# A change to a kernel

A Trainium2 kernel in raw Bass. Each change is traced through the code before it is run; then its result is given, and at the end why.

## The inputs

The reference program's inputs, by name, type and shape:

~~~text
L0_attn_x: float32 [4, 256, 256]
L0_attn_Wq: float32 [256, 256]
L0_attn_Wk: float32 [256, 128]
L0_attn_Wv: float32 [256, 128]
L0_attn_Wo: float32 [256, 256]
L0_attn_lam_q1: float32 [8]
L0_attn_lam_k1: float32 [8]
L0_attn_lam_q2: float32 [8]
L0_attn_lam_k2: float32 [8]
L0_attn_g: float32 [16]
L0_ffn_router_w: float32 [8, 256]
L0_ffn_gate_up_proj: float32 [8, 256, 1024]
L0_ffn_down_proj: float32 [8, 512, 256]
L0_ffn_shared_gate_w: float32 [256, 512]
L0_ffn_shared_up_w: float32 [256, 512]
L0_ffn_shared_down_w: float32 [512, 256]
~~~

## The kernel

This version passes the check below. Parts that the changes do not touch are left out, as marked.

~~~python
from contextlib import ExitStack
import math
import concourse.bass as bass
from concourse import mybir
ALU = mybir.AluOpType
ACT = mybir.ActivationFunctionType
AX_X = mybir.AxisListType.X
F32 = mybir.dt.float32
F32R = mybir.dt.float32r
BF16 = mybir.dt.bfloat16
I32 = mybir.dt.int32
U32 = mybir.dt.uint32
P = 128
BATCH, SEQ, DIM = 4, 256, 256
TILES = BATCH * SEQ // P
HALVES = SEQ // P
KC = DIM // P
EXPERTS, INNER = 8, 512
# ... lines 19 to 23 left out
HEADS, KV_HEADS = 16, 8
QSUB, KSUB = 2 * HEADS, 2 * KV_HEADS
HD = DIM // HEADS // 2
VD = 2 * HD
SLOT = 32
GROUPS = QSUB // 4
# ... lines 30 to 44 stand in the diff
                 down, sh_gate, sh_up, sh_down, ident_in, tables_in, rope_in, out):
    x_rows = x_in.rearrange("b (i p) d -> (b i p) d", p=P)
    out_rows = out.rearrange("b (i p) d -> (b i p) d", p=P)
    with ExitStack() as ctx:
        def sb(name, shape, dt=F32):
            return ctx.enter_context(nc.sbuf_tensor(name, shape, dt))
        def sem(name):
            return ctx.enter_context(nc.semaphore(name))
# ... lines 53 to 57 left out
        ident = sb("ident", [P, P])
        tables = sb("tables", [P, 4, P], BF16)
        ident_b, mask_ts, mask_st, before = (tables[:, n, :] for n in range(4))
        ones_b = sb("ones_b", [P, P], BF16)
        rope = sb("rope", [P, HALVES, 2, HD])
        iota8 = sb("iota8", [P, EXPERTS])
# ... lines 64 to 70 stand in the diff
        lam_e = sb("lam_e", [P, 2])
        neg_lam = sb("neg_lam", [P, 1])
        g_col = sb("g_col", [P, 1])
        x_res = sb("x_res", [P, TILES, DIM])
        xn = sb("xn", [P, TILES, DIM])
        moved = sb("moved", [P, TILES, DIM])
# ... lines 77 to 80 left out
        xn_t = sb("xn_t", [P, TILES, KC, P])
# ... lines 82 to 101 left out
        work = sb("work", [P, 4, INNER])
        act_g, hid = work[:, 0, :], work[:, 1, :]
        hid_t = work[:, 2, :].rearrange("p (c t) -> p c t", t=P)
        y_tile = sb("y_tile", [P, DIM])
        past = work[:, 3, 0:P].rearrange("p (t e) -> p t e", e=EXPERTS)
        place = work[:, 3, P:P + TILES * EXPERTS].rearrange("p (t e) -> p t e", e=EXPERTS)
# ... lines 108 to 132 stand in the diff
        B_TURN = (B_HT, B_XT)
        B_MISC, B_O = 6, 7
# ... lines 135 to 153 stand in the diff
        s_wex = sem("expert_weights_loaded")
        s_watt = sem("attention_weights_loaded")
        s_tables = sem("tables_ready")
        s_const = sem("pool_constants")
# ... lines 158 to 167 left out
        s_turned = sem("turned_tiles_copied")
# ... lines 169 to 182 stand in the diff
        s_bscore = sem("column_scores_done")
        s_exp = sem("exp_done")
# ... lines 185 to 197 stand in the diff
        names = ("xn_stored", "logits_done", "top_ready", "score_ready", "onehot_ready", "ranks_done",
# ... lines 199 to 202 left out
        class Chain:
            def __init__(self, eng, s, base=0, passed=None):
                self.eng, self.s, self.base, self.passed, self.n = eng, s, base, passed, 0
            def step(self, ins):
                self.n += 1
                ins.then_inc(self.s, 1)
                self.eng.wait_ge(self.s, self.base + self.n)
                if self.passed is not None:
# ... lines 211 to 216 stand in the diff
                                  max_val=TILES + ROUTED_MAX - less)
        @block.sync
        def _(sp):
            for j in range(TILES):
                sp.dma_start(x_res[:, j, :], x_rows[j * P:(j + 1) * P, :]).then_inc(s_x, 16)
            sp.dma_start(ident[:], ident_in).then_inc(s_small, 16)
            sp.dma_start(work[:, 0, :], tables_in.rearrange("p n m -> p (n m)")).then_inc(s_small, 16)
            sp.dma_start(w_rt[:], router_t.rearrange("(c p) e -> p c e", p=P)).then_inc(s_small, 16)
            sp.dma_start(rope[:], rope_in.rearrange("(i p) a d -> p i a d", p=P)).then_inc(s_small, 16)
            for n, v in enumerate((lam_q1, lam_k1, lam_q2, lam_k2)):
                sp.dma_start(lam_in[:, n, :], v.rearrange("(a d) -> a d", a=1).to_broadcast([P, HD]))\
                    .then_inc(s_small, 16)
            for h in range(P // VD):
                sp.dma_start(g_col[h * VD:(h + 1) * VD, :], g.rearrange("(d a) -> d a", a=1))\
                    .then_inc(s_small, 16)
# ... lines 232 to 236 left out
            for k in range(2):
# ... lines 238 to 252 left out
                routed, last = tile_count(sp, TILES), tile_count(sp, TILES + 1)
# ... lines 254 to 266 left out
            with sp.Fori(0, TILES) as j:
                sp.wait_ge(s_res, 2 * TILES + j + 1)
                sp.dma_start(out_rows[bass.ds(j * P, P), :], one(x_res, j)).then_inc(s_out, 16)
            sp.wait_ge(s_out, 16 * TILES)
        @block.gpsimd
        def _(pool):
            chain = Chain(pool, s_pool)
            pool.memset(zero_row[:], 0.0).then_inc(s_const, 1)
            pool.memset(ones_b[:], 1.0).then_inc(s_const, 1)
            pool.memset(ones8[:], 1.0).then_inc(s_const, 1)
            pool.memset(minus_half[:], -0.5).then_inc(s_const, 1)
            pool.iota(iota8[:], [[1, EXPERTS]], base=-EXPERTS, channel_multiplier=0,
                      allow_small_or_imprecise_dtypes=True).then_inc(s_const, 1)
            pool.iota(steps[:], [[1, ROUTED_MAX + 1]], base=0, channel_multiplier=0,
                      allow_small_or_imprecise_dtypes=True).then_inc(s_const, 1)
            pool.iota(steps_128[:], [[P, TILES]], base=0, channel_multiplier=0,
                      allow_small_or_imprecise_dtypes=True).then_inc(s_const, 1)
# ... lines 284 to 297 stand in the diff
                pool.sem_inc(s_passed, 1)
            def rstds(n):
                pool.wait_ge(s_mv, TILES * (n + 1))
                chain.step(pool.tensor_scalar(var_eps[:], mean_var[:, :, 1], LN_EPS, None, ALU.add))
                pool.tensor_tensor(rstd[:], var_eps[:], minus_half[:, 0:TILES], ALU.pow)\
                    .then_inc(s_rstd, 1)
            def route(k):
# ... lines 305 to 316 left out
                loop_wait(s["y_stored"], routed * 16)
                for j in range(TILES):
                    pool.indirect_dma_start(
# ... lines 320 to 383 stand in the diff
        def _(dve):
            chain = Chain(dve, s_dve)
            def layernorm(n):
# ... lines 387 to 390 left out
                with dve.Fori(0, TILES) as j:
                    dve.bn_stats(one(stats, j), one(x_res, j)).then_inc(s_stat, 1)
# ... lines 393 to 441 left out
            def experts(k):
# ... lines 443 to 481 left out
                dve.tensor_copy(y_tile[:], ps[:, B_Y, 0:DIM]).then_inc(s["y_ready"], 1)
                dve.wait_ge(s["gathered"], 16 * TILES)
# ... lines 484 to 542 stand in the diff
                    dve.tensor_tensor(x_res[:, j, :], x_res[:, j, :], ps[:, j % 2, 0:DIM], ALU.add)\
                        .then_inc(s_res, 1)
            dve.memset(tile_expert[:, 0:TILES], SHARED).then_inc(s_dve, 1)
            chain.n += 1
# ... lines 547 to 552 stand in the diff
            dve.wait_ge(s_small, 16 * N_SMALL)
            pairs = lam_in[:].rearrange("p (n two) d -> p n two d", two=2)
            chain.step(dve.tensor_tensor(lam_pr[:], pairs[:, :, 0, :], pairs[:, :, 1, :], ALU.mult))
            dve.tensor_reduce(lam_s[:], lam_pr[:], AX_X, ALU.add).then_inc(s_lam, 1)
            dve.wait_ge(s_watt, 16 * 4)
            dve.tensor_scalar(w_o[:], w_o[:], g_col[:], 1.0 - LAMBDA_INIT, ALU.mult, ALU.mult)\
                .then_inc(s_wo, 1)
            dve.wait_ge(s_lame, 1)
# ... lines 561 to 569 stand in the diff
            experts(1)
        @block.scalar
        def _(act):
            halves = ((sh_gate, 0), (sh_up, INNER))
            for w, at in halves:
# ... lines 575 to 591 left out
            def experts(k):
                s = ffn[k]
                def tile(i):
                    act.wait_ge(s["gate_up_done"], i + 1)
                    act.wait_ge(s["hidden_ready"], i)
                    act.activation(act_g, ps[:, B_GATE, :], ACT.Silu).then_inc(s["silu_done"], 1)
# ... lines 598 to 604 left out
                with act.Fori(1, TILES) as i:
                    tile(i)
                act.wait_ge(s["plan_ready"], 2)
# ... lines 608 to 649 stand in the diff
        @block.tensor
        def _(pe):
            def turn(n, src, ready):
                for f in range(TURNS):
                    ready(f)
                    if n * TURNS + f >= 2:
                        pe.wait_ge(s_turned, n * TURNS + f - 1)
                    for m in range(2 * KC):
                        j, c = 2 * f + m // KC, m % KC
                        ins = pe.transpose(ps[:, B_TURN[f % 2], m * P:(m + 1) * P],
                                           src[:, j, c * P:(c + 1) * P], ident[:])
                    ins.then_inc(s_turn, 1)
            def ln_ready(n):
                return lambda f: pe.wait_ge(s_xn, n * TILES + 2 * f + 2)
            def route(k):
# ... lines 665 to 667 left out
                for j in range(TILES):
                    for c in range(KC):
                        ins = pe.matmul(ps[:, B_LOGIT, j * EXPERTS:(j + 1) * EXPERTS], xn_t[:, j, c, :],
# ... lines 671 to 677 left out
                for j in range(TILES):
                    ins = pe.matmul(ps[:, B_COUNT, 0:EXPERTS], ones_b[:], onehot_b[:, j, :],
                                    start=(j == 0), stop=(j == TILES - 1))
                ins.then_inc(s["ranks_done"], 1)
            def experts(k):
                s = ffn[k]
                def turn_x(i):
                    pe.wait_ge(s["tile_loaded"], (i + 1) * 16)
                    pe.wait_ge(s["tile_t_ready"], i)
                    for c in range(KC):
                        ins = pe.transpose(ps[:, B_XT, c * P:(c + 1) * P], x_tile[:, c * P:(c + 1) * P],
# ... lines 689 to 747 left out
                last = tile_count(pe, 1)
                down_of(last, dn(expert_of(last)))
            def qkv():
                pe.wait_ge(s_watt, 16 * 4)
# ... lines 752 to 770 stand in the diff
                    pe.matmul(bank.rearrange("p (a c) -> p a c", a=2)[:, :, 0:P], ident_b,
                              mask.unsqueeze(1).to_broadcast([P, 2, P]), start=True, stop=False,
                              skip_group_check=True)
                for part in range(2):
                    for m in range(2):
                        r = SLOT * (2 * h + m)
# ... lines 777 to 849 stand in the diff
                    pe.wait_ge(s_turned, 2 * TURNS + j // 2 + 1)
                    if j >= 2:
                        pe.wait_ge(s_res, TILES + j - 1)
                    for c in range(KC):
                        ins = pe.matmul(ps[:, j % 2, 0:DIM], xn_t[:, j, c, :], w_o[:, c, :],
                                        start=(c == 0), stop=(c == KC - 1))
# ... lines 856 to 870 stand in the diff
            experts(1)
# ... lines 872 to 875 left out
def _constants():
    import numpy as np
    at = np.arange(P)
# ... lines 879 to 884 left out
    cos, sin = np.cos(angle), np.sin(angle)
    rope = np.stack([np.concatenate([cos, cos], 1), np.concatenate([sin, -sin], 1)], axis=1)
# ... lines 887 to 905 left out
~~~

## The check

Each version is built for the chip and then run in the instruction-level simulator with its race detector on. The run must end, and the outputs must be finite and agree with the reference within bounds. A version can fail by a data race, a semaphore race, a deadlock, NaN or inf, wrong values, a read of memory that it has not written, or a refusal by the build. The simulator fills memory that was never written with NaN and refuses most reads of bytes that still belong to an earlier tile.

## Change 1, to the kernel above

~~~diff
--- before.py
+++ after.py
@@ -30,15 +30,16 @@
 SPAN = 3 * P
 LN_EPS, RMS_EPS = 1e-5, 1e-6
 LAMBDA_INIT = 0.8 - 0.6 * math.exp(-0.3 * 12)
-LAG_B, LAG_PV, LAG_O = 2, 3, 4
-SETS = 3
+ALL_GROUPS = BATCH * GROUPS
+LAG_B, LAG_PV, LAG_DIF, LAG_SUM, AHEAD = 2, 3, 4, 5, 3
+FIRST = 5
+RING, RING_T = 8, 4
+SET_OF = {("A", 0): 0, ("A", 1): 1, ("B", 0): 0, ("B", 1): 2}
 ROWS_A, ROWS_B = 3 * HD, 3 * HD + 2
 TURNS = TILES // 2
 LESS = (0, 1, TILES, TILES + 1)
-N_CONST = 19
+N_CONST = 16
 N_SMALL = 8 + P // VD
-POOL_STEPS = HALVES * 13 + GROUPS + 1
-DVE_STEPS = 5
 QK_LIMIT = 2.0 ** 60
 N_QKV = DIM + 2 * KV_HEADS * VD
 def bass_macaron(nc, x_in, wq, wk, wv, wo, lam_q1, lam_k1, lam_q2, lam_k2, g, router_t, gate_up,
@@ -64,7 +65,7 @@
         steps = sb("steps", [P, ROUTED_MAX + 1])
         steps_128 = sb("steps_128", [P, TILES])
         ones8 = sb("ones8", [P, EXPERTS])
-        minus_half = sb("minus_half", [P, 2 * HEADS])
+        minus_half = sb("minus_half", [P, TILES * HEADS])
         lam_in = sb("lam_in", [P, 4, HD])
         lam_pr = sb("lam_pr", [P, 2, HD])
         lam_s = sb("lam_s", [P, 2])
@@ -108,25 +109,27 @@
         place2 = work[:, 3, 2 * P:2 * P + TILES * EXPERTS].rearrange("p (t e) -> p t e", e=EXPERTS)
         zero_row = y_tile
         q_all = xn[:].rearrange("p t (n d) -> p t n d", d=HD)
-        kv_all = xn_t[:].rearrange("p t c m -> p t (c m)")
-        v_now = sb("v_now", [P, HALVES, KV_HEADS, SLOT])
-        rot_a = work[:, 2, 0:(QSUB + KSUB) * HD].rearrange("p (n d) -> p n d", d=HD)
-        rot_b = work[:, 3, 0:(QSUB + KSUB) * HD].rearrange("p (n d) -> p n d", d=HD)
-        q_pad = sb("q_pad", [P, HALVES, QSUB, SLOT])
-        k_pad = sb("k_pad", [P, HALVES, KSUB, 2, SLOT])
-        qk_t = sb("qk_t", [P, 4, 2, SEQ], F32R)
+        k_all = xn_t[:].rearrange("p t c m -> p t (c m)")
+        v_all = sb("v_all", [P, TILES, KV_HEADS * VD])
+        v_pad = sb("v_pad", [P, RING, HALVES, SLOT])
+        probs = sb("probs", [P, 4, 2, SPAN])
+        qk_in = work[:, 0:2, 0:SPAN].rearrange("p a (n d) -> p a n d", d=HD)
+        rot_cos = probs[:, 0:2, 0, :].rearrange("p a (n d) -> p a n d", d=HD)
+        rot_sin = probs[:, 0:2, 1, :].rearrange("p a (n d) -> p a n d", d=HD)
+        q_pad = sb("q_pad", [P, RING, HALVES, 4, SLOT], F32R)
+        k_pad = sb("k_pad", [P, RING_T, HALVES, 4, SLOT], F32R)
+        ident_r = sb("ident_r", [P, P], F32R)
+        qk_t = sb("qk_t", [P, RING_T, 2, SEQ], F32R)
         qm_t = sb("qm_t", [P, 2, SEQ], F32R)
-        blk_max = sb("blk_max", [P, QSUB, 4])
-        probs = sb("probs", [P, 4, 2, SPAN])
+        blk_max = sb("blk_max", [P, 4 * RING_T, 4])
+        neg_max = sb("neg_max", [P, HALVES, 4 * RING_T])
         o_t = x_t[:].rearrange("p c t -> p (c t)")
-        o_tok = sb("o_tok", [P, HALVES, QSUB, VD + 1])
-        neg_max = sb("neg_max", [P, HALVES, QSUB])
-        o_inv = sb("o_inv", [P, HALVES * QSUB])
-        o_dif = work[:, 0, :].rearrange("p (n d) -> p n d", d=VD)
-        o_sq = work[:, 1, :].rearrange("p (n d) -> p n d", d=VD)
-        o_ms = sb("o_ms", [P, HALVES * HEADS])
-        o_me = sb("o_me", [P, HALVES * HEADS])
-        o_rs = sb("o_rs", [P, HALVES * HEADS])
+        o_inv = sb("o_inv", [P, HALVES, 4])
+        o_sc = sb("o_sc", [P, 2, HALVES, 4, VD])
+        o_sq = sb("o_sq", [P, 2, HALVES, 2, VD])
+        o_ms = sb("o_ms", [P, TILES * HEADS])
+        o_me = sb("o_me", [P, TILES * HEADS])
+        o_rs = sb("o_rs", [P, TILES * HEADS])
         attn = moved
         ps = ctx.enter_context(nc.psum_tensor("ps", [P, 8, 512], F32))
         B_GATE, B_UP, B_HT, B_XT, B_Y, B_LOGIT, B_RANK, B_COUNT = range(8)
@@ -135,19 +138,6 @@
         slots_x = nc.dram_tensor("slots_x", (SLOT_TILES * P, DIM), F32).ap()
         slots_y = nc.dram_tensor("slots_y", (ROUTED_SLOTS * P, DIM), F32).ap()
         routed_x, shared_x = slots_x[0:ROUTED_SLOTS * P, :], slots_x[ROUTED_SLOTS * P:, :]
-        order = []
-        for u in range(GROUPS + LAG_O):
-            if u < GROUPS:
-                order += [("A", u, 0), ("A", u, 1)]
-            if 0 <= u - LAG_B < GROUPS:
-                order += [("B", u - LAG_B, 0), ("B", u - LAG_B, 1)]
-        score_set = {unit: n % SETS for n, unit in enumerate(order)}
-        set_before = {unit: order[n - SETS] if n >= SETS else None for n, unit in enumerate(order)}
-        misc_order = [("QK", 0)]
-        for u in range(GROUPS + LAG_O):
-            misc_order += [(kind, g) for kind, g in (("QK", u + 1), ("QM", u - LAG_B), ("O", u - LAG_O))
-                           if 0 <= g < GROUPS]
-        UNITS = 2 * GROUPS
         s_x = sem("x_loaded")
         s_small = sem("small_loaded")
         s_wsh = sem("shared_weights_loaded")
@@ -169,14 +159,19 @@
         s_res = sem("residual_updated")
         s_out = sem("out_stored")
         s_qkv = sem("qkv_done")
-        s_qkvc = sem("qkv_copied")
+        s_clamp = sem("qk_clamped")
+        s_vall = sem("v_copied")
+        s_cos = sem("cos_parts")
+        s_sin = sem("sin_parts")
+        s_rot = sem("qk_rotated")
+        s_hi = sem("qk_high_parts")
         s_pad = sem("qk_split")
-        s_vnow = sem("v_ready")
         s_fill = sem("qk_turned")
         s_filc = sem("qk_turned_copied")
         s_ascore = sem("row_scores_done")
         s_max = sem("row_max_done")
         s_row = sem("neg_row_max_ready")
+        s_neghi = sem("neg_max_high_part")
         s_neg = sem("neg_max_ready")
         s_qm = sem("q_max_turned")
         s_qmc = sem("q_max_copied")
@@ -185,13 +180,14 @@
         s_pv = sem("pv_done")
         s_oc = sem("o_copied")
         s_ot = sem("o_turned")
-        s_otc = sem("o_tokens_copied")
+        s_inv = sem("o_inverses")
+        s_scaled = sem("o_scaled")
+        s_dif = sem("o_differences")
+        s_sq = sem("o_squares")
         s_ms = sem("o_square_sums")
         s_rs = sem("o_rstd")
         s_attn = sem("attn_ready")
         s_passed = sem("pool_waits_passed")
-        s_pin = sem("pool_loop_chain")
-        s_din = sem("dve_loop_chain")
         s_wo = sem("wo_scaled")
         s_proj = sem("projected")
         block = ctx.enter_context(nc.Block())
@@ -211,6 +207,16 @@
                     self.eng.sem_inc(self.passed, 1)
         def one(t, j):
             return t[:, bass.ds(j, 1), :].rearrange("p a d -> p (a d)")
+        def rows_of(t, b, g, cols):
+            return t[:, bass.ds((b + g // GROUPS) * HALVES, HALVES), cols]
+        def attention_steps(eng, step):
+            for u in range(FIRST):
+                step(0, u)
+            with eng.Fori(0, BATCH - 1) as b:
+                for u in range(FIRST, FIRST + GROUPS):
+                    step(b, u)
+            for u in range(FIRST + (BATCH - 1) * GROUPS, ALL_GROUPS + LAG_SUM):
+                step(0, u)
         def tile_count(eng, less=0):
             at = LESS.index(less)
             return eng.value_load(n_tiles[0:1, at:at + 1], min_val=2 * TILES - less,
@@ -284,14 +290,11 @@
             pool.memset(blk_max[:, :, 0:1], 3e38).then_inc(s_const, 1)
             for at, less in enumerate(LESS):
                 pool.memset(n_base[:, at:at + 1], float(TILES - less)).then_inc(s_const, 1)
-            pool.memset(q_pad[:], 0.0).then_inc(s_const, 1)
-            pool.memset(k_pad[:], 0.0).then_inc(s_const, 1)
-            pool.memset(v_now[:], 0.0).then_inc(s_const, 1)
-            pool.wait_ge(s_const, 15)
-            for i in range(HALVES):
-                pool.memset(k_pad[:, i].rearrange("p k u s -> p (k u) s")[:, :, ROWS_A:ROWS_B], 1.0)\
-                    .then_inc(s_const, 1)
-                pool.memset(v_now[:, i, :, VD:VD + 1], 1.0).then_inc(s_const, 1)
+            pool.memset(k_pad[:].bitcast(F32), 1.0).then_inc(s_const, 1)
+            pool.memset(q_pad[:].bitcast(F32), 0.0).then_inc(s_const, 1)
+            pool.memset(v_pad[:], 0.0).then_inc(s_const, 1)
+            pool.wait_ge(s_const, N_CONST - 1)
+            pool.memset(v_pad[:, :, :, VD:VD + 1], 1.0).then_inc(s_const, 1)
             pool.wait_ge(s_const, N_CONST)
             def loop_wait(s, value):
                 pool.wait_ge(s, value)
@@ -320,64 +323,71 @@
                         out=moved[:, j, :], out_offset=None, in_=slots_y,
                         in_offset=bass.IndirectOffsetOnAxis(ap=pos_u[:, j:j + 1], axis=0))\
                         .then_inc(s["gathered"], 16)
-            def attention(b):
-                own = Chain(pool, s_pin, b * POOL_STEPS, s_passed)
-                for i in range(HALVES):
-                    q_in = one(xn, b * HALVES + i).rearrange("p (n d) -> p n d", d=HD)
-                    k_in = one(kv_all, b * HALVES + i)[:, 0:KSUB * HD].rearrange("p (n d) -> p n d", d=HD)
-                    cos, sin = rope[:, i, 0:1, :], rope[:, i, 1:2, :]
-                    low, high = slice(0, HD // 2), slice(HD // 2, HD)
-                    for t, at, n in ((q_in, 0, QSUB), (k_in, QSUB, KSUB)):
-                        r = slice(at, at + n)
-                        pool.tensor_tensor(rot_a[:, r, :], t, cos.to_broadcast([P, n, HD]), ALU.mult)\
-                            .then_inc(s_pin, 1)
-                        pool.tensor_tensor(rot_b[:, r, low], t[:, :, high],
-                                           sin[:, :, low].to_broadcast([P, n, HD // 2]), ALU.mult)\
-                            .then_inc(s_pin, 1)
-                        own.n += 2
-                        own.step(pool.tensor_tensor(rot_b[:, r, high], t[:, :, low],
-                                                    sin[:, :, high].to_broadcast([P, n, HD // 2]),
-                                                    ALU.mult))
-                    own.step(pool.tensor_tensor(rot_a, rot_a, rot_b, ALU.add))
-                    q, k = rot_a[:, 0:QSUB, :], rot_a[:, QSUB:QSUB + KSUB, :]
-                    pool.tensor_copy(q_pad[:, i, :, 0:HD].bitcast(F32R), q).then_inc(s_pin, 1)
-                    pool.tensor_copy(q_pad[:, i, :, 2 * HD:3 * HD].bitcast(F32R), q).then_inc(s_pin, 1)
-                    own.n += 2
-                    for u in range(2):
-                        for h in range(2):
-                            ins = pool.tensor_copy(
-                                k_pad[:, i, :, u, h * HD:(h + 1) * HD].bitcast(F32R), k)
-                            if (u, h) != (1, 1):
-                                ins.then_inc(s_pin, 1)
-                                own.n += 1
-                    own.step(ins)
-                    for u in range(2):
-                        pool.tensor_tensor(k_pad[:, i, :, u, 2 * HD:3 * HD], k,
-                                           k_pad[:, i, :, u, 0:HD], ALU.subtract).then_inc(s_pad, 1)
-                    pool.tensor_tensor(q_pad[:, i, :, HD:2 * HD], q, q_pad[:, i, :, 0:HD],
-                                       ALU.subtract).then_inc(s_pad, 1)
-                    loop_wait(s_pad, (b * HALVES + i + 1) * 3)
-                for i in range(HALVES):
-                    pool.tensor_copy(v_now[:, i, :, 0:VD],
-                                     one(kv_all, b * HALVES + i)[:, KSUB * HD:]
-                                     .rearrange("p (n d) -> p n d", d=VD)).then_inc(s_vnow, 1)
-                for g in range(GROUPS):
-                    r = slice(4 * g, 4 * g + 4)
-                    loop_wait(s_row, b * GROUPS + g + 1)
-                    own.step(pool.tensor_copy(q_pad[:, :, r, ROWS_A].bitcast(F32R), neg_max[:, :, r]))
-                    pool.tensor_tensor(q_pad[:, :, r, ROWS_A + 1], neg_max[:, :, r],
-                                       q_pad[:, :, r, ROWS_A], ALU.subtract).then_inc(s_neg, 1)
-                loop_wait(s_ms, b + 1)
-                own.step(pool.tensor_scalar(o_me[:], o_ms[:], 1.0 / VD, RMS_EPS, ALU.mult, ALU.add))
-                pool.tensor_tensor(o_rs[:], o_me[:], minus_half[:], ALU.pow).then_inc(s_rs, 1)
-                assert own.n == POOL_STEPS, own.n
+            def rotary():
+                pool.wait_ge(s_small, 16 * N_SMALL)
+                low, high = slice(0, HD // 2), slice(HD // 2, HD)
+                for j in range(TILES):
+                    sin = rope[:, j % HALVES, 1:2, :]
+                    pool.wait_ge(s_clamp, j + 1)
+                    if j >= 2:
+                        pool.wait_ge(s_rot, 2 * (j - 1))
+                    for to, frm in ((low, high), (high, low)):
+                        pool.tensor_tensor(rot_sin[:, j % 2, :, to], qk_in[:, j % 2, :, frm],
+                                           sin[:, :, to].to_broadcast([P, QSUB + KSUB, HD // 2]),
+                                           ALU.mult).then_inc(s_sin, 1)
+            def split(b, g):
+                r = g % RING
+                qd = slice(4 * (g % GROUPS) * HD, (4 * (g % GROUPS) + 4) * HD)
+                q = rows_of(xn, b, g, qd).rearrange("p i (n d) -> p i n d", d=HD)
+                k = rows_of(k_all, b, g, qd).rearrange("p i (n d) -> p i n d", d=HD)
+                if g >= RING:
+                    loop_wait(s_pv, b * GROUPS + g - RING + 1)
+                vd = slice(g % GROUPS * VD, (g % GROUPS + 1) * VD)
+                pool.tensor_copy(v_pad[:, r, :, 0:VD], rows_of(v_all, b, g, vd)).then_inc(s_hi, 1)
+                for at in (0, 2):
+                    pool.tensor_copy(q_pad[:, r, :, :, at * HD:(at + 1) * HD], q).then_inc(s_hi, 1)
+                for at in (0, 1):
+                    pool.tensor_copy(k_pad[:, g % RING_T, :, :, at * HD:(at + 1) * HD], k).then_inc(s_hi, 1)
+                loop_wait(s_hi, (b * GROUPS + g + 1) * 5)
+                pool.tensor_tensor(q_pad[:, r, :, :, HD:2 * HD], q,
+                                   q_pad[:, r, :, :, 0:HD].bitcast(F32), ALU.subtract).then_inc(s_pad, 1)
+                pool.tensor_tensor(k_pad[:, g % RING_T, :, :, 2 * HD:3 * HD], k,
+                                   k_pad[:, g % RING_T, :, :, 0:HD].bitcast(F32), ALU.subtract).then_inc(s_pad, 1)
+            def split_max(b, g):
+                r, m = g % RING, slice(4 * (g % RING_T), 4 * (g % RING_T) + 4)
+                loop_wait(s_row, b * GROUPS + g + 1)
+                pool.tensor_copy(q_pad[:, r, :, :, ROWS_A], neg_max[:, :, m]).then_inc(s_neghi, 1)
+                pool.wait_ge(s_neghi, b * GROUPS + g + 1)
+                pool.tensor_tensor(q_pad[:, r, :, :, ROWS_A + 1], neg_max[:, :, m],
+                                   q_pad[:, r, :, :, ROWS_A].bitcast(F32), ALU.subtract)\
+                    .then_inc(s_neg, 1)
+            def difference(b, g):
+                hd = slice(2 * (g % GROUPS) * VD, (2 * (g % GROUPS) + 2) * VD)
+                o = rows_of(attn, b, g, hd).rearrange("p i (n d) -> p i n d", d=VD)
+                pair = o_sc[:, g % 2].rearrange("p i (n two) d -> p i n two d", two=2)
+                loop_wait(s_scaled, b * GROUPS + g + 1)
+                pool.tensor_tensor(o, pair[:, :, :, 0, :], pair[:, :, :, 1, :], ALU.add)\
+                    .then_inc(s_dif, 1)
+                loop_wait(s_dif, b * GROUPS + g + 1)
+                pool.tensor_tensor(o_sq[:, g % 2], o, o, ALU.mult).then_inc(s_sq, 1)
+            def attention(b, u):
+                if 0 <= u - LAG_DIF < ALL_GROUPS:
+                    difference(b, u - LAG_DIF)
+                if u + AHEAD < ALL_GROUPS:
+                    split(b, u + AHEAD)
+                if u < ALL_GROUPS:
+                    split_max(b, u)
             rstds(0)
             route(0)
             rstds(1)
-            pool.wait_ge(s_small, 16 * N_SMALL)
-            pool.wait_ge(s_qkvc, 3 * TILES)
-            with pool.Fori(0, BATCH) as b:
-                attention(b)
+            rotary()
+            pool.wait_ge(s_rot, 2 * TILES)
+            for g in range(AHEAD):
+                split(0, g)
+            attention_steps(pool, attention)
+            pool.wait_ge(s_ms, ALL_GROUPS)
+            chain.step(pool.tensor_scalar(o_me[:], o_ms[:], 1.0 / VD, RMS_EPS, ALU.mult, ALU.add))
+            pool.tensor_tensor(o_rs[:], o_me[:], minus_half[:], ALU.pow).then_inc(s_rs, 1)
             rstds(2)
             route(1)
         @block.vector
@@ -484,59 +494,73 @@
                 for j in range(TILES):
                     dve.scalar_tensor_tensor(x_res[:, j, :], moved[:, j, :], 0.5, x_res[:, j, :],
                                              ALU.mult, ALU.add).then_inc(s_res, 1)
-            def qkv():
-                for j in range(TILES):
-                    bank = ps[:, j % 2, :]
+            def rotary():
+                def add(j):
+                    dve.wait_ge(s_cos, j + 1)
+                    dve.wait_ge(s_sin, 2 * (j + 1))
+                    dve.tensor_tensor(q_all[:, j], rot_cos[:, j % 2, 0:QSUB], rot_sin[:, j % 2, 0:QSUB],
+                                      ALU.add).then_inc(s_rot, 1)
+                    twice = [P, KSUB, 2, HD]
+                    dve.tensor_tensor(k_all[:, j].rearrange("p (n u d) -> p n u d", u=2, d=HD),
+                                      rot_cos[:, j % 2, QSUB:].unsqueeze(2).to_broadcast(twice),
+                                      rot_sin[:, j % 2, QSUB:].unsqueeze(2).to_broadcast(twice),
+                                      ALU.add).then_inc(s_rot, 1)
+                for j in range(TILES):
                     dve.wait_ge(s_qkv, j + 1)
-                    dve.tensor_scalar(xn[:, j, :], bank[:, 0:DIM], QK_LIMIT, -QK_LIMIT, ALU.min, ALU.max)\
-                        .then_inc(s_qkvc, 1)
-                    dve.tensor_scalar(kv_all[:, j, 0:KSUB * HD], bank[:, DIM:DIM + KSUB * HD],
-                                      QK_LIMIT, -QK_LIMIT, ALU.min, ALU.max).then_inc(s_qkvc, 1)
-                    dve.tensor_copy(kv_all[:, j, KSUB * HD:], bank[:, DIM + KSUB * HD:N_QKV])\
-                        .then_inc(s_qkvc, 1)
+                    if j >= 2:
+                        dve.wait_ge(s_sin, 2 * (j - 1))
+                    dve.tensor_scalar(qk_in[:, j % 2].rearrange("p n d -> p (n d)"), ps[:, j % 2, 0:SPAN],
+                                      QK_LIMIT, -QK_LIMIT, ALU.min, ALU.max).then_inc(s_clamp, 1)
+                    if j >= 1:
+                        add(j - 1)
+                    dve.wait_ge(s_clamp, j + 1)
+                    dve.tensor_tensor(rot_cos[:, j % 2], qk_in[:, j % 2],
+                                      rope[:, j % HALVES, 0:1, :].to_broadcast([P, QSUB + KSUB, HD]),
+                                      ALU.mult).then_inc(s_cos, 1)
+                add(TILES - 1)
             def row_max(b, g):
+                m = 4 * (g % RING_T)
                 for h in range(2):
-                    st = score_set["A", g, h]
-                    dve.wait_ge(s_ascore, b * UNITS + 2 * g + h + 1)
-                    dve.tensor_reduce(blk_max[:, 4 * g + 2 * h:4 * g + 2 * h + 2, 1:4],
+                    st = SET_OF["A", h]
+                    dve.wait_ge(s_ascore, (b * GROUPS + g) * 2 + h + 1)
+                    dve.tensor_reduce(blk_max[:, m + 2 * h:m + 2 * h + 2, 1:4],
                                       ps[:, 2 * st:2 * st + 2, 0:SPAN].rearrange("p a (c k) -> p a c k", k=P),
                                       AX_X, ALU.max, negate=True).then_inc(s_max, 1)
-                r = slice(4 * g, 4 * g + 4)
-                dve.wait_ge(s_max, b * UNITS + 2 * g + 2)
-                dve.tensor_reduce(neg_max[:, :, r].rearrange("p i r -> p r i"),
-                                  blk_max[:, r, :].rearrange("p r (i two) -> p r i two", two=2),
+                dve.wait_ge(s_max, (b * GROUPS + g) * 2 + 2)
+                dve.tensor_reduce(neg_max[:, :, m:m + 4].rearrange("p i r -> p r i"),
+                                  blk_max[:, m:m + 4, :].rearrange("p r (i two) -> p r i two", two=2),
                                   AX_X, ALU.min).then_inc(s_row, 1)
-            def o_tokens(b, g):
+            def scale(b, g):
+                o = ps[:, B_O, SEQ:2 * SEQ].rearrange("p (i r d) -> p i r d", i=HALVES, d=SLOT)
                 dve.wait_ge(s_ot, b * GROUPS + g + 1)
-                dve.tensor_copy(o_tok[:, :, 4 * g:4 * g + 4, :],
-                                ps[:, B_MISC, 0:SEQ].rearrange("p (i r d) -> p i r d", i=HALVES, d=SLOT)
-                                [:, :, :, 0:VD + 1]).then_inc(s_otc, 1)
-            def attention(b):
-                own = Chain(dve, s_din, b * DVE_STEPS)
-                for u in range(GROUPS + LAG_O):
-                    if u < GROUPS:
-                        row_max(b, u)
-                    if u >= LAG_O:
-                        o_tokens(b, u - LAG_O)
-                dve.wait_ge(s_otc, (b + 1) * GROUPS)
-                o = o_tok[:].rearrange("p i n d -> p (i n) d")
-                both = [P, HALVES * QSUB, VD]
-                half = [P, HALVES * HEADS, VD]
-                own.step(dve.reciprocal(o_inv[:], o[:, :, VD]))
-                odd = o_inv[:].rearrange("p (n two) -> p n two", two=2)[:, :, 1]
-                own.step(dve.tensor_scalar(odd, odd, neg_lam[:], None, ALU.mult))
-                own.step(dve.tensor_tensor(o[:, :, 0:VD], o[:, :, 0:VD],
-                                           o_inv[:].unsqueeze(2).to_broadcast(both), ALU.mult))
-                pair = o.rearrange("p (n two) d -> p n two d", two=2)[:, :, :, 0:VD]
-                own.step(dve.tensor_tensor(o_dif, pair[:, :, 0, :], pair[:, :, 1, :], ALU.add))
-                own.step(dve.tensor_tensor(o_sq, o_dif, o_dif, ALU.mult))
-                dve.tensor_reduce(o_ms[:], o_sq, AX_X, ALU.add).then_inc(s_ms, 1)
-                dve.wait_ge(s_rs, b + 1)
-                dve.tensor_tensor(attn[:, bass.ds(b * HALVES, HALVES), :]
-                                  .rearrange("p i (n d) -> p (i n) d", d=VD),
-                                  o_dif, o_rs[:].unsqueeze(2).to_broadcast(half), ALU.mult)\
-                    .then_inc(s_attn, 1)
-                assert own.n == DVE_STEPS, own.n
+                dve.reciprocal(o_inv[:], o[:, :, :, VD]).then_inc(s_inv, 1)
+                dve.wait_ge(s_inv, (b * GROUPS + g) * 2 + 1)
+                odd = o_inv[:].rearrange("p i (n two) -> p i n two", two=2)[:, :, :, 1]
+                dve.tensor_scalar(odd, odd, neg_lam[:], None, ALU.mult).then_inc(s_inv, 1)
+                if g >= 2:
+                    dve.wait_ge(s_dif, b * GROUPS + g - 1)
+                dve.wait_ge(s_inv, (b * GROUPS + g) * 2 + 2)
+                dve.tensor_tensor(o_sc[:, g % 2], o[:, :, :, 0:VD],
+                                  o_inv[:].unsqueeze(3).to_broadcast([P, HALVES, 4, VD]), ALU.mult)\
+                    .then_inc(s_scaled, 1)
+            def sum_squares(b, g):
+                dve.wait_ge(s_sq, b * GROUPS + g + 1)
+                o = o_ms[:].rearrange("p (t n) -> p t n", n=HEADS)
+                dve.tensor_reduce(rows_of(o, b, g, slice(2 * (g % GROUPS), 2 * (g % GROUPS) + 2)),
+                                  o_sq[:, g % 2], AX_X, ALU.add).then_inc(s_ms, 1)
+            def attention(b, u):
+                if u < ALL_GROUPS:
+                    row_max(b, u)
+                if 0 <= u - LAG_SUM < ALL_GROUPS:
+                    sum_squares(b, u - LAG_SUM)
+                if 0 <= u - LAG_PV < ALL_GROUPS:
+                    scale(b, u - LAG_PV)
+            def normalise():
+                dve.wait_ge(s_rs, 1)
+                for j in range(TILES):
+                    o = attn[:, j, :].rearrange("p (n d) -> p n d", d=VD)
+                    dve.tensor_tensor(o, o, o_rs[:, j * HEADS:(j + 1) * HEADS].unsqueeze(2)
+                                      .to_broadcast([P, HEADS, VD]), ALU.mult).then_inc(s_attn, 1)
             def project():
                 for j in range(TILES):
                     dve.wait_ge(s_proj, j + 1)
@@ -547,6 +571,7 @@
             dve.wait_ge(s_const, N_CONST)
             dve.wait_ge(s_small, 16 * N_SMALL)
             dve.tensor_copy(tables[:].rearrange("p n m -> p (n m)"), work[:, 0, :]).then_inc(s_tables, 1)
+            dve.tensor_copy(ident_r[:], ident[:]).then_inc(s_tables, 1)
             layernorm(0)
             plan(0)
             experts(0)
@@ -561,9 +586,9 @@
             chain.step(dve.scalar_tensor_tensor(neg_lam[:], lam_e[:, 1:2], -LAMBDA_INIT, lam_e[:, 0:1],
                                                 ALU.add, ALU.subtract))
             layernorm(1)
-            qkv()
-            with dve.Fori(0, BATCH) as b:
-                attention(b)
+            rotary()
+            attention_steps(dve, attention)
+            normalise()
             project()
             layernorm(2)
             plan(1)
@@ -608,42 +633,46 @@
                 n = tile_count(act)
                 with act.Fori(TILES, n) as i:
                     tile(i)
-            def attention(b):
-                def copy_qk(g):
-                    act.wait_ge(s_fill, b * GROUPS + g + 1)
-                    act.activation(qk_t[:, g % 4].rearrange("p a t -> p (a t)"), ps[:, B_MISC, :], ACT.Copy)\
-                        .then_inc(s_filc, 1)
-                copy_qk(0)
-                for u in range(GROUPS + LAG_O):
-                    if u + 1 < GROUPS:
-                        copy_qk(u + 1)
-                    g = u - LAG_B
-                    if 0 <= g < GROUPS:
-                        act.wait_ge(s_qm, b * GROUPS + g + 1)
-                        if g >= 2:
-                            act.wait_ge(s_bscore, b * UNITS + 2 * (g - 1))
-                        act.activation(qm_t[:, g % 2, :], ps[:, B_MISC, 0:SEQ], ACT.Copy)\
-                            .then_inc(s_qmc, 1)
-                        for h in range(2):
-                            st = score_set["B", g, h]
-                            act.wait_ge(s_bscore, b * UNITS + 2 * g + h + 1)
-                            if g >= 2:
-                                act.wait_ge(s_pv, b * GROUPS + g - 1)
-                            act.activation(probs[:, (2 * g + h) % 4], ps[:, 2 * st:2 * st + 2, 0:SPAN],
-                                           ACT.Exp, scale=HD ** -0.5).then_inc(s_exp, 1)
-                    g = u - LAG_PV
-                    if 0 <= g < GROUPS:
-                        act.wait_ge(s_pv, b * GROUPS + g + 1)
-                        if g >= 1:
-                            act.wait_ge(s_ot, b * GROUPS + g)
-                        act.activation(o_t, ps[:, B_O, 0:SEQ], ACT.Copy).then_inc(s_oc, 1)
+            def copy_v():
+                for j in range(TILES):
+                    act.wait_ge(s_clamp, j + 1)
+                    act.activation(v_all[:, j, :],
+                                   ps[:, j % 2, SPAN:N_QKV],
+                                   ACT.Copy).then_inc(s_vall, 1)
+            def copy_qk(b, g):
+                act.wait_ge(s_fill, b * GROUPS + g + 1)
+                act.activation(qk_t[:, g % RING_T].rearrange("p a t -> p (a t)"), ps[:, B_MISC, :], ACT.Copy)\
+                    .then_inc(s_filc, 1)
+            def copy_qm(b, g):
+                act.wait_ge(s_qm, b * GROUPS + g + 1)
+                act.activation(qm_t[:, g % 2, :], ps[:, B_MISC, 0:SEQ], ACT.Copy).then_inc(s_qmc, 1)
+            def copy_o(b, g):
+                act.wait_ge(s_pv, b * GROUPS + g + 1)
+                act.activation(o_t, ps[:, B_O, 0:SEQ], ACT.Copy).then_inc(s_oc, 1)
+            def exponentials(b, g):
+                for h in range(2):
+                    st = SET_OF["B", h]
+                    act.wait_ge(s_bscore, (b * GROUPS + g) * 2 + h + 1)
+                    act.activation(probs[:, (2 * g + h) % 4], ps[:, 2 * st:2 * st + 2, 0:SPAN],
+                                   ACT.Exp, scale=HD ** -0.5).then_inc(s_exp, 1)
+            def attention(b, u):
+                if 0 <= u - LAG_B < ALL_GROUPS:
+                    copy_qm(b, u - LAG_B)
+                if 0 <= u - LAG_PV < ALL_GROUPS:
+                    copy_o(b, u - LAG_PV)
+                if 0 <= u - LAG_B < ALL_GROUPS:
+                    exponentials(b, u - LAG_B)
+                if u + 2 < ALL_GROUPS:
+                    copy_qk(b, u + 2)
             turned(0)
             experts(0)
             act.wait_ge(s_lam, 1)
             act.activation(lam_e[:], lam_s[:], ACT.Exp).then_inc(s_lame, 1)
             turned(1)
-            with act.Fori(0, BATCH) as b:
-                attention(b)
+            copy_v()
+            copy_qk(0, 0)
+            copy_qk(0, 1)
+            attention_steps(act, attention)
             turned(2)
             turned(3)
             experts(1)
@@ -752,19 +781,13 @@
                 for j in range(TILES):
                     pe.wait_ge(s_turned, TURNS + j // 2 + 1)
                     if j >= 2:
-                        pe.wait_ge(s_qkvc, 3 * (j - 1))
+                        pe.wait_ge(s_vall, j - 1)
                     for c in range(KC):
                         ins = pe.matmul(ps[:, j % 2, :], xn_t[:, j, c, :], w_qkv[:, c, :],
                                         start=(c == 0), stop=(c == KC - 1))
                     ins.then_inc(s_qkv, 1)
-            def set_free(b, unit):
-                last = set_before[unit]
-                if last is not None:
-                    kind, g, h = last
-                    pe.wait_ge(s_max if kind == "A" else s_exp, b * UNITS + 2 * g + h + 1)
             def scores(b, kind, g, h):
-                st = score_set[kind, g, h]
-                set_free(b, (kind, g, h))
+                st = SET_OF[kind, h]
                 mask = mask_ts if kind == "A" else mask_st
                 for m in range(2):
                     bank = ps[:, 2 * st + m, :]
@@ -777,73 +800,78 @@
                         bank = ps[:, 2 * st + m, :]
                         if kind == "A":
                             rows = slice(r, r + ROWS_A)
-                            w = qk_t[rows, g % 4, 0, part * P:(part + 1) * P]
-                            x = qk_t[rows, g % 4, 1, 0:(part + 1) * P]
+                            w = qk_t[rows, g % RING_T, 0, part * P:(part + 1) * P]
+                            x = qk_t[rows, g % RING_T, 1, 0:(part + 1) * P]
                             o = bank[:, 0:P] if part == 0 else bank[:, P:SPAN]
                         else:
                             rows = slice(r, r + ROWS_B)
-                            w = qk_t[rows, g % 4, 1, part * P:(part + 1) * P]
+                            w = qk_t[rows, g % RING_T, 1, part * P:(part + 1) * P]
                             x = qm_t[rows, g % 2, part * P:SEQ]
                             o = bank[:, 0:SEQ] if part == 0 else bank[:, SEQ:SPAN]
                         ins = pe.matmul(o, w, x, start=False, stop=True, skip_group_check=True)
                 ins.then_inc(s_ascore if kind == "A" else s_bscore, 1)
-            def attention(b):
-                def misc_free(use):
-                    at = misc_order.index(use)
-                    if at > 0:
-                        kind, g = misc_order[at - 1]
-                        pe.wait_ge({"QK": s_filc, "QM": s_qmc, "O": s_otc}[kind], b * GROUPS + g + 1)
-                def turn_qk(g):
-                    misc_free(("QK", g))
-                    for n in range(2):
-                        for i in range(HALVES):
-                            src = q_pad[:, i, 4 * g:4 * g + 4].rearrange("p n s -> p (n s)") if n == 0 \
-                                else k_pad[:, i, 2 * g:2 * g + 2].rearrange("p k u s -> p (k u s)")
-                            ins = pe.transpose(ps[:, B_MISC, (2 * n + i) * P:(2 * n + i + 1) * P], src,
-                                               ident[:])
-                    ins.then_inc(s_fill, 1)
-                pe.wait_ge(s_pad, (b + 1) * 3 * HALVES)
-                turn_qk(0)
-                pe.wait_ge(s_vnow, (b + 1) * HALVES)
-                for u in range(GROUPS + LAG_O):
-                    if u < GROUPS:
-                        pe.wait_ge(s_filc, b * GROUPS + u + 1)
-                        scores(b, "A", u, 0)
-                        scores(b, "A", u, 1)
-                    if u + 1 < GROUPS:
-                        turn_qk(u + 1)
-                    g = u - LAG_B
-                    if 0 <= g < GROUPS:
-                        pe.wait_ge(s_neg, b * GROUPS + g + 1)
-                        misc_free(("QM", g))
-                        for i in range(HALVES):
-                            ins = pe.transpose(ps[:, B_MISC, i * P:(i + 1) * P],
-                                               q_pad[:, i, 4 * g:4 * g + 4].rearrange("p n s -> p (n s)"),
-                                               ident[:])
-                        ins.then_inc(s_qm, 1)
-                        pe.wait_ge(s_qmc, b * GROUPS + g + 1)
-                        scores(b, "B", g, 0)
-                        scores(b, "B", g, 1)
-                    g = u - LAG_PV
-                    if 0 <= g < GROUPS:
-                        pe.wait_ge(s_exp, b * UNITS + 2 * g + 2)
-                        if g > 0:
-                            pe.wait_ge(s_oc, b * GROUPS + g)
-                        for i in range(HALVES):
-                            for r in range(4):
-                                pr = probs[:, (2 * g + r // 2) % 4, r % 2, :]
-                                ins = pe.matmul(ps[SLOT * r:SLOT * (r + 1), B_O, i * P:SEQ],
-                                                v_now[:, i, g, :], pr[:, 0:SEQ] if i == 0 else pr[:, SEQ:SPAN],
-                                                start=(i == 0), stop=(i == 1), skip_group_check=True)
-                        ins.then_inc(s_pv, 1)
-                    g = u - LAG_O
-                    if 0 <= g < GROUPS:
-                        pe.wait_ge(s_oc, b * GROUPS + g + 1)
-                        misc_free(("O", g))
-                        for i in range(HALVES):
-                            ins = pe.transpose(ps[:, B_MISC, i * P:(i + 1) * P], o_t[:, i * P:(i + 1) * P],
-                                               ident[:])
-                        ins.then_inc(s_ot, 1)
+            def turn_pads(g, keys):
+                for i in range(HALVES):
+                    pad = k_pad[:, g % RING_T, i] if keys else q_pad[:, g % RING, i]
+                    w = pad.rearrange("p n s -> p (n s)")
+                    at = (HALVES * keys + i) * P
+                    ins = pe.matmul(ps[:, B_MISC, at:at + P], w, ident_r[:], start=True, stop=True,
+                                    skip_group_check=True)
+                return ins
+            def turn_qk(b, g):
+                pe.wait_ge(s_pad, (b * GROUPS + g + 1) * 2)
+                turn_pads(g, 0)
+                turn_pads(g, 1).then_inc(s_fill, 1)
+            def p_v(b, g):
+                pe.wait_ge(s_exp, (b * GROUPS + g) * 2 + 2)
+                if g >= 1:
+                    pe.wait_ge(s_scaled, b * GROUPS + g)
+                for i in range(HALVES):
+                    for r in range(4):
+                        pr = probs[:, (2 * g + r // 2) % 4, r % 2, :]
+                        ins = pe.matmul(ps[SLOT * r:SLOT * (r + 1), B_O, i * P:SEQ], v_pad[:, g % RING, i, :],
+                                        pr[:, 0:SEQ] if i == 0 else pr[:, SEQ:SPAN],
+                                        start=(i == 0), stop=(i == 1), skip_group_check=True)
+                ins.then_inc(s_pv, 1)
+            def turn_o(b, g):
+                pe.wait_ge(s_oc, b * GROUPS + g + 1)
+                for i in range(HALVES):
+                    ins = pe.transpose(ps[:, B_O, SEQ + i * P:SEQ + (i + 1) * P], o_t[:, i * P:(i + 1) * P],
+                                       ident[:])
+                ins.then_inc(s_ot, 1)
+            def attention(b, u):
+                g_b, g_pv = u - LAG_B, u - LAG_PV
+                with_b, with_pv = 0 <= g_b < ALL_GROUPS, 0 <= g_pv < ALL_GROUPS
+                if u < ALL_GROUPS:
+                    pe.wait_ge(s_filc, b * GROUPS + u + 1)
+                    if g_b >= 1:
+                        pe.wait_ge(s_exp, (b * GROUPS + g_b) * 2 - 1)
+                    elif u >= 1:
+                        pe.wait_ge(s_max, 2 * u - 1)
+                    scores(b, "A", u, 0)
+                    if u >= 1:
+                        pe.wait_ge(s_max, (b * GROUPS + u) * 2)
+                    scores(b, "A", u, 1)
+                if with_b:
+                    pe.wait_ge(s_neg, b * GROUPS + g_b + 1)
+                    turn_pads(g_b, 0).then_inc(s_qm, 1)
+                if with_pv:
+                    p_v(b, g_pv)
+                if with_b:
+                    pe.wait_ge(s_qmc, b * GROUPS + g_b + 1)
+                    if u < ALL_GROUPS:
+                        pe.wait_ge(s_max, (b * GROUPS + u) * 2 + 1)
+                    else:
+                        pe.wait_ge(s_exp, (b * GROUPS + g_b) * 2 - 1)
+                    scores(b, "B", g_b, 0)
+                if with_pv:
+                    turn_o(b, g_pv)
+                if with_b:
+                    if g_b >= 1:
+                        pe.wait_ge(s_exp, (b * GROUPS + g_b) * 2)
+                    scores(b, "B", g_b, 1)
+                if u + 2 < ALL_GROUPS:
+                    turn_qk(b, u + 2)
             def project():
                 pe.wait_ge(s_wo, 1)
                 for j in range(TILES):
@@ -856,15 +884,17 @@
                     ins.then_inc(s_proj, 1)
             pe.wait_ge(s_small, 16 * N_SMALL)
             pe.wait_ge(s_const, N_CONST)
-            pe.wait_ge(s_tables, 1)
+            pe.wait_ge(s_tables, 2)
             turn(0, xn, ln_ready(0))
             route(0)
             experts(0)
             turn(1, xn, ln_ready(1))
             qkv()
-            with pe.Fori(0, BATCH) as b:
-                attention(b)
-            turn(2, attn, lambda f: pe.wait_ge(s_attn, BATCH))
+            turn_qk(0, 0)
+            pe.wait_ge(s_filc, 1)
+            turn_qk(0, 1)
+            attention_steps(pe, attention)
+            turn(2, attn, lambda f: pe.wait_ge(s_attn, 2 * f + 2))
             project()
             turn(3, xn, ln_ready(2))
             route(1)
~~~

### Trace

1. Hunks in order, without judgement.
   - Constants: lags, `FIRST`, `RING`, `RING_T` and a fixed `SET_OF`; `N_CONST` 19 to 16.
   - Buffers: new `v_all`, `v_pad`, `probs` aliases, F32R pads, `ident_r`, `qk_t` with a ring of 4, `o_sc`, `o_sq`; larger `o_ms`, `o_me`, `o_rs`.
   - Ordering tables `order`, `misc_order`, `set_before` removed.
   - Semaphores: per-stage ones replace `s_pin`, `s_din`, `s_otc`, `s_qkvc`, `s_vnow`.
   - Helpers `rows_of` and `attention_steps`.
   - Pool: new memsets, `rotary`, `split`, `split_max`, `difference`, one final rstd.
   - Vector: `rotary`, `row_max`, `scale`, `sum_squares`, `normalise`.
   - Scalar: `copy_v`, `copy_qk`, `copy_qm`, `copy_o`, `exponentials`.
   - Tensor: `scores` without `set_free`, `turn_pads`, `p_v`, `turn_o`, a new step and prologue; the `misc_free` waits on bank 6 are gone.

2. Constants. Seven memsets and iotas precede `blk_max`, which is the eighth; four `n_base` make 12; `k_pad`, `q_pad`, `v_pad` make 15. `wait_ge(s_const, N_CONST - 1)` waits for 15, then the ones column makes 16. The count agrees, and the ones are written after the zeros.

3. Step driver. Unrolled u=0..4, loop b=0..2 with u=5..12, tail u=29..36. Effective u in the loop is 8b+u, 5 to 28, so nothing is skipped or repeated. Ring periods 2, 4 and 8 divide 8. The last in-loop split is b=2, u=12: g=15, effective 31, rows (2+1)*2=6..7. In range.

4. Rotary. Does `k_all[:, j]`, which is `xn_t`, get overwritten while matmul j reads it? `add(j)` waits for `s_cos` j+1, behind `s_clamp`, behind `s_qkv` j+1, so the matmul is done. `rot_sin` slot j%2 waits `s_rot` 2(j-1), both adds of tile j-2. `qk_in` waits `s_sin` 2(j-1). Bank j%2: Vector clamps, Scalar waits `s_clamp`, Tensor waits `s_vall` j-1, so no two engines share the bank. Closed.

5. Score sets. A0 and B0 share banks 0-1. At u=1, A0 waits `s_max` 1 (A0(0)); u=2 waits 3 (A0(1)). B0(0) at u=2 waits `s_max` 5 (A0(2)). A0(3), g_b=1, waits `s_exp` 1 (B0(0)). Middle u=10: g_b=8, `s_exp` 15 is B0(7). Tail u=32: g_b=30, `s_exp` 59 is B0(29). A1 on banks 2-3 waits `s_max` 2u; B1 on banks 4-5 waits `s_exp` 2g_b. All match.

6. Ring buffers whose waits were removed. `o_t`: `copy_o(g)` waits `s_pv` g+1; `p_v(g)` waits `s_scaled` g; `scale(g-1)` waits `s_ot` g. Closed by that chain. `probs`: `copy_o(g-1)` precedes `exponentials(g)` on Scalar and waits `s_pv` g, covering g-2. `qk_t`: `copy_qk(u+2)` overwrites group u-2, whose B scores were awaited by `exponentials(u-2)`. `k_pad`: split(u+3) overwrites group u-1; `split_max(u-1)` already waited for its row maxima, which follow its A scores and its turn. Closed.

7. Bank 7. `p_v` writes columns 0:256 and `turn_o` 256:512. `turn_o` waits `s_oc`, so the Scalar read is finished; the next `p_v` waits `s_scaled`, so the Vector read is finished. Closed.

8. Bank 6, `B_MISC`. Writers are `turn_qk`, all 512 columns, and the QM `turn_pads(g_b, 0)`, columns 0:256. Readers are the Scalar copies. Which wait keeps a write behind the previous copy?
   - Prologue: `turn_qk(0, 0)`; `pe.wait_ge(s_filc, 1)`; `turn_qk(0, 1)`. Fill 1 now stands in bank 6 and needs `s_filc` = 2 before reuse.
   - u=0: `pe.wait_ge(s_filc, b * GROUPS + u + 1)` asks for 1, already met. A0(0) and A1(0) have no other wait, since both tests need u>=1. `with_b` and `with_pv` are false.
   - Then `turn_qk(b, u + 2)` for group 2 has only `pe.wait_ge(s_pad, 6)`, and writes all of bank 6.

9. Could `s_pad` 6 imply the copy of fill 1? It counts Pool's splits of groups 0, 1 and 2, issued by `for g in range(AHEAD): split(0, g)` before `attention_steps`. Those wait on `s_hi` only (g < `RING`), after `s_rot`. Pool waits on nothing that Scalar's `copy_qk(0, 1)` produces. On Scalar, `copy_qk(0, 1)` waits `s_fill` 2 and then reads `ps[:, B_MISC, :]`. So Scalar's read of fill 1 and Tensor's write of fill 2 have no edge between them. The engines are independent processors; the matmuls of A(0) lying between give time, not order.

10. Later trips. u=1 waits `s_filc` 2, then `turn_qk(3)` overwrites fill 2, which needs 3. Its `s_max` 1 and 2 come from Vector over A(0), and A(0) needs only fill 0; no edge there either. u=2 waits 3, and QM(0) overwrites fill 3, which needs 4; `s_neg` 1 comes from Pool and Vector, not from that copy. Middle u=10: the wait is 11, while fill 11 needs 12. The extra waits are `s_exp` 15, met before `exponentials(7)` finishes h=1, and `s_neg` 9. On Scalar `copy_qk(11)` comes after those exponentials, so QM(8) is unordered too. The wait on `s_qmc` does put `turn_qk` behind the copies from u=2 on, but it comes after the QM write. Each trip from 0 on lacks the edge.

11. Does the same bank also collide physically? The Trainium skill's PSUM page says a TensorE write and a ScalarE read of one bank and quadrant at once raise `PSUM_COLLISION`, and that guarding is by bank. Here even the bytes coincide.

12. Deadlock. Step u of Tensor needs `scale(u-4)` from Vector step u-1; Vector's `sum_squares(u-5)` needs Pool's `difference(u-5)`, from Pool step u-1; Pool's split needs `p_v(u-5)`. These three point backward, and no cycle appears among them.

13. Weighing. Counts, rings and score sets hold. The missing wait on `s_filc` for the latest fill of bank 6 is unordered on every schedule, first at u=0 between `copy_qk(0, 1)` and `turn_qk(0, 2)`. A stale or mixed `qk_t` could follow, but the race detector should meet the unordered pair first. The forecast is a data race in bank 6.

Verdict before the run: it fails with a data race (chance of passing: 6 in 100).

### Result

The version failed with a data race.

~~~text
PsumBankConflict: PSUM bank conflict (core 0): PE WRITE(ps) and the earlier Activation READ(ps) both use PSUM bank 6, partitions 0-31, and nothing orders them: the earlier instruction is Activation instruction #83 and engine PE is only synchronized with Activation instructions through #82.
Prior Instruction I-2115 : ACT Activation wait:S[qk_turned]>=2 out=[dt.float32r@qk_t_set+512:[[2048, 128], [1, 512]]] in=[dt.float32@ps_set+3072:[[4096, 128], [1, 512]], 0, 1, 0] func=ActivationFunctionType.Copy  update:S[qk_turned_copied]++1
Current Instruction I-2816 :  PE Matmult wait:S[qk_split]>=6 out=[dt.float32@ps_set+3072:[[4096, 128], [1, 128]]] in=[dt.float32r@ident_r_set:[[128, 128], [1, 128]], dt.float32r@q_pad_set+512:[[2048, 128], [1, 128]]] start_tensor_calc=True stop_tensor_calc=True tile_size=(128, 128) tile_position=(0, 0) 
~~~

## Trying a fix

Steps 8 to 10 found this fault: I-2816 is `turn_qk(0, 2)` behind `s_pad` 6, and I-2115, Activation #83, is `copy_qk(0, 1)`, while PE knows only #82. Both kinds of bank 6 write need `s_filc` of the latest fill; waits placed there leave the A scores free.

~~~diff
--- before.py
+++ after.py
@@ -820,4 +820,6 @@
                 return ins
             def turn_qk(b, g):
+                if g >= 1:
+                    pe.wait_ge(s_filc, b * GROUPS + g)
                 pe.wait_ge(s_pad, (b * GROUPS + g + 1) * 2)
                 turn_pads(g, 0)
@@ -854,4 +856,5 @@
                     scores(b, "A", u, 1)
                 if with_b:
+                    pe.wait_ge(s_filc, b * GROUPS + min(g_b + 4, ALL_GROUPS))
                     pe.wait_ge(s_neg, b * GROUPS + g_b + 1)
                     turn_pads(g_b, 0).then_inc(s_qm, 1)
~~~

Fill g now follows the copy of fill g-1. The QM write at step u follows copy u+2, the latest fill then issued, and `min` holds the tail at 32, the last count. Each awaited copy stands in an earlier Scalar step, so no cycle arises. In the loop the counts reach at most 30. The remaining risk is a second fault hidden so far, perhaps in left-out lines; the printed rings and score sets held when recounted. Chance of passing: 86 in 100.

The patched version passed the check.

The run confirms that the printed pair in bank 6 is ordered and that no further fault shows in the simulator; the patched version was not run on a chip. The patch cures the fault, giving up only the racing overlap, but no run tested either wait alone. "Each awaited copy stands in an earlier Scalar step" is false for counts 1 and 2: those copies precede `attention_steps`. "Follows copy u+2" holds only for the count: up to u=30 the QM write awaits `s_filc` = u+2, which is the copy of fill u+1; `copy_qk(u+2)` and its fill, issued up to u=29, come later. From u=2 on, `s_qmc` already guards `turn_qk`.

## Why change 1 failed

The rule is the message's own: two engines' accesses to one PSUM bank on the same partitions need an order. Before the change `misc_free` supplied it, awaiting the previous user of `B_MISC` in `misc_order` before each `turn_qk`, QM or O write except the first of a batch. Between batches `s_pad` supplied it, since Pool had waited for `s_ms`, which Vector raised only after its last copy out of the bank.

A chip would be exposed too: the Trainium skill's PSUM page makes such an overlap a `PSUM_COLLISION` with wrong reads, and fill 1 could be overwritten before its copy.

The trace in hindsight. Steps 8 and 9 decided it, and the printed waits `>=2` and `>=6` confirm their counts.

Step 10 is false in "Each trip from 0 on lacks the edge". The edge is missing for u=0 to 30; at u=31 the step's own `s_filc` wait is 32, the copy of the last fill, and later trips make no fill. The same step's list of extra waits at u=10 omits `s_max` 20, which comes from the row maxima of A(9) and gives no edge either. Step 1 is false in listing `qk_t` among the new buffers: it had the same shape, with a ring of 4, before the change.

The overwrite by `turn_qk(3)` at u=1 and the QM overwrites of step 10 are further unordered pairs. The failing run stopped before them, so it did not show them; the patched version guards the first with the wait in `turn_qk` and the others with `min(g_b + 4, ALL_GROUPS)`. Its simulator pass agrees with the closings in steps 4 to 7 and with step 12.

To carry over. When a change removes per-use waits on a shared PSUM bank, check for each write that some wait, direct or through a chain, covers the latest access of another engine to the same bank and partitions, not only the one before it. Check this in the prologue, in the first trips and for every writer of the bank.
